# A change to a kernel

A Trainium2 kernel in raw Bass. Each change is traced through the code before it is run; then its result is given, and at the end why.

## The inputs

The reference program's inputs, by name, type and shape:

~~~text
x: float32 [32, 256, 256]
ctx_1024: float32 [32, 77, 256]
mask_1xSxS2_ff0: float32 [1, 256, 77]
g_xattn: float32 [2]
g_ffn: float32 [2]
L0_xattn_kernel_q: float32 [1, 1, 256, 256]
L0_xattn_kernel_k: float32 [1, 1, 256, 256]
L0_xattn_kernel_v: float32 [1, 1, 256, 256]
L0_xattn_bias_q: float32 [256]
L0_xattn_bias_k: float32 [256]
L0_xattn_bias_v: float32 [256]
L0_ffn_k0: bool [512, 1024]
L0_ffn_k1: bool [1024, 1024]
L0_ffn_k2: bool [1024, 256]
L0_ffn_s0: float32 []
L0_ffn_s1: float32 []
L0_ffn_s2: float32 []
L1_xattn_Wq: float32 [256, 256]
L1_xattn_Wkv: float32 [32, 256]
L1_xattn_Wc: float32 [256, 256]
L1_ffn_gate_w: float32 [256, 64]
L1_ffn_shared_gate_w: float32 [256, 1]
L1_ffn_shared_gate_up_w: float32 [256, 1024]
L1_ffn_shared_down_w: float32 [512, 256]
L1_ffn_expert_gate_up_w: float32 [64, 256, 256]
L1_ffn_expert_down_w: float32 [64, 128, 256]
~~~

## The kernel

This version passes the check below. Parts that the changes do not touch are left out, as marked.

~~~python
from contextlib import ExitStack
import numpy as np
import concourse.bass as bass
from concourse import mybir
F32 = mybir.dt.float32
F16 = mybir.dt.float16
BF16 = mybir.dt.bfloat16
I32 = mybir.dt.int32
U32 = mybir.dt.uint32
U8 = mybir.dt.uint8
ALU = mybir.AluOpType
ACT = mybir.ActivationFunctionType
AX = mybir.AxisListType.X
P = 128
NB, S, D = 32, 256, 256
S2 = 77
T2, C2 = S // P, D // P
F = 1024
FK = F // P
H, DH = 16, 16
HC = P // DH
HB = HC // 2
VW = DH + 1
E, IE, IS, CAP, TOPK = 64, 128, 512, 128, 8
SK = IS // P
NT = NB * S
XR = D + E
EPS = 1e-5
WS = 64.0
HS = 1.0 / 32
NEG = -1e30
XD = 4
GUESS = float(0x5F3759DF - (2 ** 23 + 2 ** 31) // 2)
def w(eng, sem, value):
    if isinstance(value, int) and value <= 0:
        return
    eng.wait_ge(sem, value)
class Many:
    def __init__(self, sem, per):
        self.sem, self.per = sem, per
    def nth(self, j, b):
        return b * self.per + j + 1
class Steps:
    def __init__(self, eng, sem, per):
        self.eng, self.sem, self.per = eng, sem, per
    def start(self, b):
        self.base, self.k = b * self.per, 0
# ... lines 48 to 51 left out
    def wait(self):
        self.eng.wait_ge(self.sem, self.base + self.k)
    def end(self):
        assert self.k == self.per, (self.k, self.per)
def build(nc, x, ctxT, maskT, g_xattn, g_ffn, wq0, wk0, wv0, bq0, bk0, bv0, k0, k1, k2, s0, s1, s2,
          wqT1, wkvT1, wcT1, gates_w, sgu_w, sdown_w, egu_w, edown_w, out, xrows, table):
    es = ExitStack()
    with es:
        def sb(name, shape, dt=F32):
            return es.enter_context(nc.sbuf_tensor(name, shape, dt))
        def sem(name):
            return es.enter_context(nc.semaphore(name))
        def sems(name, n):
            return [sem(f"{name}{i}") for i in range(n)]
        def many(name, per):
            return Many(sem(name), per)
        bank = [es.enter_context(nc.psum_tensor(f"bank{i}", [P, 512], F32)) for i in range(2)]
        ps_lg = es.enter_context(nc.psum_tensor("ps_lg", [P, 2, 512], F32))
        ps_pt0 = es.enter_context(nc.psum_tensor("ps_pt0", [P, 512], F32))
        ps_m = es.enter_context(nc.psum_tensor("ps_m", [P, 512], F32))
        ps_tr = es.enter_context(nc.psum_tensor("ps_tr", [P, 512], F32))
        ps_yo = es.enter_context(nc.psum_tensor("ps_yo", [P, 512], F32))
        ps_pt = [ps_pt0, ps_yo]
        ps_turned = [ps_tr, ps_tr, ps_pt0, ps_tr, ps_tr]
        ps_eg = [ps_tr, ps_m]
        def two(ap):
            return ap[:, :].rearrange("p (a n) -> p a n", a=2)
        ident = sb("ident", [P, P])
        ones16 = sb("ones16", [P, P], F16)
# ... lines 81 to 87 left out
        tokf = sb("tokf", [P, T2])
        toki = sb("toki", [P, T2], I32)
        sent = sb("sent", [E, CAP], I32)
        sc = sb("sc", [P, 16])
        G0X, F0, G1X, G1F = (sc[:, i:i + 1] for i in range(4))
        raw = sb("raw", [P, 7])
        tg = sb("tg", [P, 4])
# ... lines 95 to 102 left out
        VN = D + DH
# ... lines 104 to 184 left out
        x4 = sb("x4", [P, T2, D])
        slots_row = sb("slots_row", [E, CAP], I32)
        slots_f = sb("slots_f", [E, CAP])
        ids = sb("ids", [P, E], I32)
        gid = [sb(f"gid{i}", [P, 1], I32) for i in range(XD)]
        aid = [sb(f"aid{i}", [P, 1], I32) for i in range(XD)]
        xg = [sb(f"xg{i}", [P, XR]) for i in range(XD)]
        ew_h = [sb(f"ew{i}_h", [P, 3, D], F16) for i in range(XD)]
        ew_l = [sb(f"ew{i}_l", [P, 3, D], F16) for i in range(XD)]
        ew = [sb(f"ew{i}", [P, 3, D]) for i in range(2)]
        eg_h = [sb(f"eg{i}_h", [P, C2, P], F16) for i in range(2)]
        eg_l = [sb(f"eg{i}_l", [P, C2, P], F16) for i in range(2)]
        eth = [sb(f"eth{i}", [P, P]) for i in range(2)]
        ega = [sb(f"ega{i}", [P, P]) for i in range(2)]
        eac = [sb(f"eac{i}", [P, P]) for i in range(2)]
        ea_h = [sb(f"ea{i}_h", [P, P], F16) for i in range(2)]
        ea_l = [sb(f"ea{i}_l", [P, P], F16) for i in range(2)]
        ewt = [sb(f"ewt{i}", [P, 1]) for i in range(XD)]
        ey = [sb(f"ey{i}", [P, D]) for i in range(2)]
        consts = sem("consts")
        consts2 = sem("consts2")
        split_in, bools_in = sems("split_in", 10), sems("bools_in", 3)
# ... lines 207 to 212 left out
        table_dma = sem("table_dma")
# ... lines 214 to 237 left out
        cp_rdy, pos_ev, slots_ok, scattered, xr_out = (sem(n) for n in ("cp_rdy", "pos_ev", "slots_ok", "scattered", "xr_out"))
        gu_rdy, gu_th, gu_ac, gu_dve = many("gu_rdy", 4), many("gu_th", 4), many("gu_ac", 4), sem("gu_dve")
        ac_hi, ac_lo = many("ac_hi", 4), many("ac_lo", 4)
        dn_rdy, x4_ok, x4_out, tok_ok = sem("dn_rdy"), sem("x4_ok"), sem("x4_out"), sem("tok_ok")
        e_x, e_w = sems("e_x", XD), sems("e_w", 2)
        ids_in, ids_f, ids_t, ids_ok, e_gid, e_aid, e_out = (
            sem(n) for n in ("ids_in", "ids_f", "ids_t", "ids_ok", "e_gid", "e_aid", "e_out"))
        e_wh, e_wl, e_tr, e_trh, e_trl, e_gu, e_th, e_ga = (
            sem(n) for n in ("e_wh", "e_wl", "e_tr", "e_trh", "e_trl", "e_gu", "e_th", "e_ga"))
        e_ac, e_ach, e_acl, e_dn, e_wt, e_y = (sem(n) for n in ("e_ac", "e_ach", "e_acl", "e_dn", "e_wt", "e_y"))
        def each_expert(eng, step):
            for e in range(XD):
                step(e, e)
            with eng.Fori(1, E // XD - 1) as i:
                for u in range(XD):
                    step(i * XD + u, u)
            for e in range(E - XD, E):
                step(e, e % XD)
        def within(e, ahead):
            return not isinstance(e, int) or 0 <= e + ahead < E
        def fold(ap):
# ... lines 259 to 278 left out
        FOR_A, FOR_C, FOR_D = range(0, 5), range(5, 8), range(8, 10)
# ... lines 280 to 284 left out
        def _(sp):
            def load_split(k):
                src, dst = splits[k][:2]
                sp.dma_start(dst, src).then_inc(split_in[k], 16)
# ... lines 289 to 298 left out
            def store_rows(b):
                sp.wait_ge(ch_ok, b + 1)
                sp.wait_ge(ln_nm[3], b + 1)
                sp.dma_start(xrows[bass.ds(b * S, S)].rearrange("(t p) n -> p t n", p=P), xr[:, :, :]).then_inc(xr_out, 16)
            def store_x4(b):
                sp.wait_ge(x4_ok, b + 1)
                sp.dma_start(out[bass.ds(b * S, S)].rearrange("(t p) n -> p t n", p=P), x4[:, :, :]).then_inc(x4_out, 16)
# ... lines 306 to 318 left out
            for k in FOR_C:
                load_split(k)
            sp.wait_ge(consts, 1)
            sp.dma_start(table.rearrange("(e c) o -> e (c o)", c=CAP), sent[:, :]).then_inc(table_dma, 16)
            sp.wait_ge(consts2, 25)
            sp.dma_start(out[NT:NT + CAP], xg[0][:, 0:D]).then_inc(table_dma, 16)
            sp.wait_ge(bools_ok, 1)
            load_split(9)
            sp.wait_ge(bools_ok, 2)
            load_split(8)
            load_x(1)
# ... lines 330 to 343 left out
            for b in range(NB - 4, NB):
                store_x4(b)
                store_rows(b)
            sp.wait_ge(scattered, 16 * T2 * TOPK * NB)
            sp.dma_start(slots_row[:, :], table.rearrange("(e c) o -> e (c o)", c=CAP)).then_inc(ids_in, 16)
            def load_weights(e, u):
                w(sp, e_wl, e - 1)
                sp.dma_start(ew[u % 2][:, 0:2, :], egu_w[bass.ds(e, 1)].rearrange("o (c p) n -> p (o c) n", p=P)).then_inc(e_w[u % 2], 16)
                sp.dma_start(ew[u % 2][:, 2, :], edown_w[bass.ds(e, 1)].rearrange("o p n -> p (o n)")).then_inc(e_w[u % 2], 16)
            each_expert(sp, load_weights)
            sp.wait_ge(e_out, 16 * E)
        @block.gpsimd
        def _(pool):
            g = nc.gpsimd
            g.iota(sent[:, :], pattern=[[1, CAP]], base=NT, channel_multiplier=0).then_inc(consts, 1)
            g.memset(ident[:, :], 0.0).then_inc(consts2, 1)
            g.memset(before16[:, :], 1.0).then_inc(consts2, 1)
            g.memset(row0[:, :], 1.0).then_inc(consts2, 1)
            g.memset(headmask[:, :], 1.0).then_inc(consts2, 1)
# ... lines 363 to 374 left out
            g.iota(iota_k[:, :], pattern=[[1, S2]], base=0, channel_multiplier=0,
                   allow_small_or_imprecise_dtypes=True).then_inc(consts2, 1)
            g.iota(ebase[:, :], pattern=[[-CAP, E]], base=NT, channel_multiplier=0,
                   allow_small_or_imprecise_dtypes=True).then_inc(consts2, 1)
            g.iota(tokf[:, :], pattern=[[P, T2]], base=-S, channel_multiplier=1,
                   allow_small_or_imprecise_dtypes=True).then_inc(consts2, 1)
            g.memset(ones16[:, :], 1.0).then_inc(consts2, 1)
            g.memset(pad_in[:, :], 0.0).then_inc(consts2, 1)
            g.memset(threehalf[:, :], 1.5).then_inc(consts2, 1)
            g.memset(carry[:, :], 0.0).then_inc(consts2, 1)
            g.memset(ctx_h[:, :, :], 0.0).then_inc(consts2, 1)
            g.memset(ctx_l[:, :, :], 0.0).then_inc(consts2, 1)
            for rows in xg:
                g.memset(rows[:, :], 0.0).then_inc(consts2, 1)
            g.memset(vc_h[:, :], 0.0).then_inc(consts2, 1)
            g.memset(vc_l[:, :], 0.0).then_inc(consts2, 1)
            g.memset(pool_pad[:, :], 0.0).then_inc(consts2, 1)
            pool.wait_ge(consts2, 25)
            def plain(site):
                return g.tensor_tensor(pool_pad[:, site:site + 1], pad_in[:, :], pad_in[:, :], ALU.mult)
            def split_ctx(b):
# ... lines 396 to 433 left out
            def keep_x1(b):
                pool.wait_ge(x1_ok, b + 1)
                w(pool, x2_ok, b)
                if not isinstance(b, int):
                    plain(2)
                g.tensor_copy(x1_kept[:, :, :], x1[:, :, :]).then_inc(x1_copied, 1)
# ... lines 440 to 464 left out
            def rows(n, last=False):
                take_ctx(n)
                if not last:
                    split_ctx(n + 1)
                    ln_norm(n + 1)
                take_keys(n)
# ... lines 471 to 475 left out
            rows(1)
            keep_x1(2)
            rows(2)
            pool.wait_ge(table_dma, 32)
            scatter(0)
            keep_x1(3)
            with pool.Fori(3, NB - 1) as n:
# ... lines 483 to 490 left out
            def gather(e, u):
                pool.wait_ge(e_gid, e + 1)
                w(pool, e_tr, e - XD + 1)
                w(pool, e_wt, e - XD + 1)
                if not isinstance(e, int):
                    plain(3).then_inc(pad_ok, 1)
                g.indirect_dma_start(
                    out=xg[u][:, :], out_offset=None, in_=xrows,
                    in_offset=bass.IndirectOffsetOnAxis(ap=gid[u][:, 0:1], axis=0),
                    bounds_check=NT - 1, oob_is_err=False).then_inc(e_x[u], 16)
            def add_out(e, u):
                pool.wait_ge(e_y, e + 1)
                pool.wait_ge(e_aid, e + 1)
                w(pool, e_out, 16 * e)
                if not isinstance(e, int):
                    plain(4).then_inc(pad_ok, 1)
                g.indirect_dma_start(
                    out=out, out_offset=bass.IndirectOffsetOnAxis(ap=aid[u][:, 0:1], axis=0),
                    in_=ey[u % 2][:, :], in_offset=None, bounds_check=NT + CAP - 1, oob_is_err=True,
                    compute_op=ALU.add).then_inc(e_out, 16)
            g.memset(pool_pad[:, 3:5], 0.0).then_inc(pad_ok, 2)
            for e in range(XD - 1):
                gather(e, e)
            def step(e, u):
                if not isinstance(e, int):
                    pool.wait_ge(pad_ok, 2 * (e - XD + 1))
                if within(e, XD - 1):
                    gather(e + XD - 1, (u - 1) % XD)
                if within(e, -1):
                    add_out(e - 1, (u - 1) % XD)
# ... lines 521 to 523 left out
        def _(act):
            a = nc.scalar
            def split_high(ks):
                for k in ks:
# ... lines 528 to 533 left out
                    else:
                        a.activation(hi, landed, ACT.Copy, scale=WS).then_inc(setup_hi, 1)
            split_high(FOR_A)
            act.wait_ge(small_dma, 16 * 9)
            a.activation(tg[:, :], raw[:, 0:4], ACT.Tanh).then_inc(gates_tanh, 1)
            act.wait_ge(consts2, 25)
            def ln_norm(i, b, src, dst):
                act.wait_ge(ln_cf[i], b + 1)
                for t in range(T2):
                    ins = a.activation(dst[:, t, 0:D], src[:, t, :], ACT.Identity, bias=nb[i][:, t:t + 1], scale=rs[i][:, t:t + 1])
                ins.then_inc(ln_nm[i], 1)
# ... lines 545 to 601 left out
            def d_gu(j, b):
                act.wait_ge(gu_rdy.sem, gu_rdy.nth(j, b))
                w(act, gu_ac.sem, gu_ac.nth(j, b - 1))
                a.activation(th[:, j, :], bank[j % 2][:, 0:S], ACT.Tanh, scale=0.5 / WS).then_inc(gu_th.sem, 1)
# ... lines 606 to 609 left out
            def first(n, c, m, d):
                if n is not None:
                    w(act, l1_rdy.sem, l1_rdy.nth(3, n - 1))
                    b_l0(0, n)
                    b_l0(1, n)
                if c is not None:
                    tr_high(2, c, xt_h[2])
                if n is not None:
                    b_l0(2, n)
                    b_l0(3, n)
                if c is not None:
                    c_qp(c)
                if n is not None:
                    b_l1(0, n)
                if c is not None:
                    c_exp(0, c)
                if n is not None:
                    b_l1(1, n)
                for r in range(4):
                    if c is not None:
                        c_pt(2 * r, c)
                        c_pt(2 * r + 1, c)
                        if r < 3:
                            c_exp(r + 1, c)
                    if n is not None and r == 1:
                        b_l1(2, n)
                    if m is not None and r == 1:
                        tr_high(0, m, xt_h[0])
                if n is not None:
                    b_l1(3, n)
            def second(n, c, m, d):
                if m is not None:
                    a_q(m)
                if c is not None:
                    tr_high(4, c, at_h)
                if m is not None:
                    a_kv(m)
                    a_vals(m)
                    a_s(m)
                    a_sv(m)
                if c is not None:
                    w(act, xr_out, 16 * c)
                    ln_norm(3, c, x3, xr)
                    tr_high(3, c, xt_h[3])
                    d_gu(0, c)
                if m is not None:
                    ln_norm(1, m, x1, xn[1])
                if c is not None:
                    d_gu(1, c)
                if m is not None:
                    tr_high(1, m, xt_h[1])
                if c is not None:
                    d_ac(0, c)
                    d_ac(1, c)
                    d_gu(2, c)
                    d_route(c)
                    d_gu(3, c)
                    d_ac(2, c)
                    d_ac(3, c)
                if n is not None:
                    ln_norm(2, n, x2, xn[2])
# ... lines 671 to 685 left out
            first(None, NB - 1, None, NB - 2)
            second(None, NB - 1, None, NB - 2)
            first(None, None, None, NB - 1)
            def split_weights(e, u):
                act.wait_ge(e_w[u % 2], (e - u % 2) * 16 + 32)
                w(act, e_dn, e - XD + 1)
                a.activation(ew_h[u][:, :, :], ew[u % 2][:, :, :], ACT.Copy, scale=WS).then_inc(e_wh, 1)
            def rows_high(e, u):
                act.wait_ge(e_tr, e + 1)
                w(act, e_gu, e - 1)
                a.activation(eg_h[u % 2][:, :, :], ps_eg[u % 2][:, 0:D].rearrange("p (c n) -> p c n", c=C2), ACT.Copy).then_inc(e_trh, 1)
            def expert(e, u):
                if within(e, 1):
                    rows_high(e + 1, (u + 1) % XD)
                act.wait_ge(e_gu, e + 1)
                w(act, e_ga, e - 1)
                a.activation(eth[u % 2][:, :], bank[u % 2][:, 0:P], ACT.Tanh, scale=0.5 / WS).then_inc(e_th, 1)
                act.wait_ge(e_ac, e + 1)
                w(act, e_dn, e - 1)
                a.activation(ea_h[u % 2][:, :], eac[u % 2][:, :], ACT.Copy).then_inc(e_ach, 1)
                if within(e, 2):
                    split_weights(e + 2, (u + 2) % XD)
            split_weights(0, 0)
            split_weights(1, 1)
            rows_high(0, 0)
            each_expert(act, expert)
        @block.tensor
        def _(pe):
            mm = nc.tensor.matmul
            def three(out_, parts, start=True, stop=True):
                seq = [(sh, mh) for sh, sl, mh, ml in parts] + [(sh, ml) for sh, sl, mh, ml in parts] \
                    + [(sl, mh) for sh, sl, mh, ml in parts]
                for i, (s_, m_) in enumerate(seq):
                    ins = mm(out_, s_, m_, start=(start and i == 0), stop=(stop and i == len(seq) - 1))
                return ins
# ... lines 721 to 865 left out
            def d_gu(j, b):
                if j < 2:
                    w(pe, l1_lo.sem, l1_lo.nth(2 + j, b + 1 if not isinstance(b, int) else min(b + 1, NB - 1)))
                else:
                    pe.wait_ge(gu_ac.sem, gu_ac.nth(j - 2, b))
                for i in range(2):
                    m = i * SK + j
                    ins = three(two(bank[j % 2])[:, i, :],
                                [(gu_h[:, c, m * P:(m + 1) * P], gu_l[:, c, m * P:(m + 1) * P], xt_h[3][:, c, :], xt_l[3][:, c, :]) for c in range(C2)])
                ins.then_inc(gu_rdy.sem, 1)
# ... lines 876 to 951 left out
            def second(n, c, m, d):
                if m is not None:
                    if c is not None:
                        pe.wait_ge(z_ok.sem, z_ok.nth(3, c))
                        pe.wait_ge(pt_lo_ok.sem, pt_lo_ok.nth(6, c))
                    a_q(m)
                if c is not None:
                    if d is not None:
                        pe.wait_ge(pos_ev, d + 1)
                    c_att(c)
                if m is not None:
                    a_kv(m)
                    a_vals(m)
                if c is not None:
                    c_wc(c)
                if m is not None:
                    a_s(m)
                if n is not None:
                    b_l2(0, n)
                if m is not None:
                    a_sv(m)
                if n is not None:
                    b_l2(1, n)
                if c is not None:
                    pe.wait_ge(tr_lo[4], c + 1)
                    transposes(3, c, xr)
                    if m is not None:
                        pe.wait_ge(vp_ev, m + 1)
                    d_route(c)
                    d_gu(0, c)
                    d_gu(1, c)
                if m is not None:
                    if c is not None:
                        pe.wait_ge(tr_lo[3], c + 1)
                    else:
                        pe.wait_ge(tr_lo[0], m + 1)
                    transposes(1, m, xn[1])
                if c is not None:
                    d_gu(2, c)
                    d_gu(3, c)
            pe.wait_ge(consts2, 25)
            pe.wait_ge(setup_lo, 5)
            first(None, None, 0, None)
            second(None, None, 0, None)
# ... lines 996 to 1013 left out
            pe.wait_ge(tr_lo[3], NB)
            pe.wait_ge(pos_ev, NB)
            pe.wait_ge(gu_ac.sem, gu_ac.nth(3, NB - 1))
            pe.wait_ge(ids_f, 1)
            nc.tensor.transpose(ps_yo[:, 0:E], slots_f[:, :], ident[0:E, 0:E]).then_inc(ids_t, 1)
            def rows_turned(e, u):
                pe.wait_ge(e_x[u], (e - u) * (16 // XD) + 16)
                w(pe, e_trl, e - 1)
                for c in range(C2):
                    ins = nc.tensor.transpose(ps_eg[u % 2][:, c * P:(c + 1) * P], xg[u][:, c * P:(c + 1) * P], ident[:, :])
                ins.then_inc(e_tr, 1)
            def down(e, u):
                pe.wait_ge(e_acl, e + 1)
                w(pe, e_y, e - 1)
                three(ps_lg[:, u % 2, 0:D], [(ea_h[u % 2][:, :], ea_l[u % 2][:, :], ew_h[u][:, 2, :], ew_l[u][:, 2, :])]).then_inc(e_dn, 1)
            def expert(e, u):
                if within(e, 1):
                    rows_turned(e + 1, (u + 1) % XD)
                pe.wait_ge(e_trl, e + 1)
                pe.wait_ge(e_wl, e + 1)
                w(pe, e_ac, e - 1)
                for g_ in range(2):
                    cc = slice(g_ * IE, (g_ + 1) * IE)
                    ins = three(bank[u % 2][:, g_ * P:(g_ + 1) * P],
                                [(ew_h[u][:, c, cc], ew_l[u][:, c, cc], eg_h[u % 2][:, c, :], eg_l[u % 2][:, c, :]) for c in range(C2)])
                ins.then_inc(e_gu, 1)
                if within(e, -1):
                    down(e - 1, (u - 1) % XD)
            rows_turned(0, 0)
            each_expert(pe, expert)
            down(E - 1, (E - 1) % XD)
        @block.vector
        def _(dve):
            v = nc.vector
            ln_chain = [Steps(dve, ln_dve[i], 10 if i else 3) for i in range(4)]
            def plain(site):
                v.memset(dve_pad[:, site:site + 1], 0.0)
# ... lines 1051 to 1064 left out
            def do(ins):
                setup.did(ins)
            def fold_gates():
# ... lines 1068 to 1082 left out
                do(v.tensor_scalar(G1X, tg[:, 1:2], 1 / WS, None, ALU.mult))
                do(v.tensor_scalar(G1F, tg[:, 3:4], 0.5 / WS, None, ALU.mult))
                do(v.tensor_scalar(sc[:, 6:7], sg[:, 1:2], 2.0 * HS, None, ALU.mult))
                do(v.tensor_scalar(sc[:, 7:8], tg[:, 3:4], 1 / WS, None, ALU.mult))
                setup.wait()
            def from_bools(k):
                dve.wait_ge(bools_in[k], 16)
                if k == 0:
                    do(v.tensor_tensor(wb0[:, :, :], byte_rows(0)[:, 0:C2, :], byte_rows(0)[:, C2:4, :], ALU.subtract))
                    setup.wait()
                    ins = v.tensor_scalar(wb0[:, :, :], wb0[:, :, :], sg[:, 0:1], None, ALU.mult)
                    setup.end()
                elif k == 1:
                    ins = v.tensor_scalar(wb1[:, :, :], byte_rows(1), 0.5, sc[:, 6:7], ALU.subtract, ALU.mult)
                else:
                    ins = v.tensor_scalar(wb2[:, :, :], byte_rows(2), 2.0, 1.0, ALU.mult, ALU.subtract)
                ins.then_inc(bools_ok, 1)
# ... lines 1100 to 1143 left out
            def tr_low(i, b, lo, hi):
                dve.wait_ge(tr_hi[i], b + 1)
                v.tensor_tensor(lo[:, :, :], two(ps_turned[i]), hi[:, :, :], ALU.subtract).then_inc(tr_lo[i], 1)
# ... lines 1147 to 1288 left out
            def d_gu(j, b):
                dve.wait_ge(gu_th.sem, gu_th.nth(j, b))
                two_ = two(bank[j % 2])
                v.scalar_tensor_tensor(ga[:, j, :], th[:, j, :], 1.0, two_[:, 0, :], ALU.add, ALU.mult).then_inc(gu_dve, 1)
                dve.wait_ge(gu_dve, 4 * b + j + 1)
                v.scalar_tensor_tensor(ac[:, j, :], ga[:, j, :], 0.5 / (WS * WS), two_[:, 1, :], ALU.mult, ALU.mult).then_inc(gu_ac.sem, 1)
# ... lines 1295 to 1305 left out
            def first(n, c, m, d):
                if n is not None:
                    b_l0(0, n)
                    b_l0(1, n)
                if c is not None:
                    tr_low(2, c, xt_l[2], xt_h[2])
                if n is not None:
                    b_l0(2, n)
                    b_l0(3, n)
                if c is not None:
                    c_qp(c)
                if c is not None:
                    c_argmax(c)
                if d is not None:
                    d_x4(d)
                if c is not None:
                    c_counts(c)
                if d is not None:
                    d_choose(d)
                if n is not None:
                    b_l1(0, n)
                if c is not None:
                    c_max(0, c)
                if m is not None:
                    ln_first(m)
                if n is not None:
                    b_l1(1, n)
                for r in range(4):
                    if m is not None and r == 2:
                        tr_low(0, m, xt_l[0], xt_h[0])
                    if c is not None:
                        if r < 3:
                            c_max(r + 1, c)
                        c_pt(2 * r, c)
                        c_pt(2 * r + 1, c)
                    if n is not None and r == 1:
                        b_l1(2, n)
                    if c is not None:
                        c_norm(r, c)
                    if d is not None and r == 2:
                        d_pos(d)
                if n is not None:
                    b_l1(3, n)
                if d is not None:
                    d_slots(d)
            def second(n, c, m, d):
                if c is not None:
                    tr_low(4, c, at_l, at_h)
                if m is not None:
                    a_v(m)
                if c is not None:
                    c_x3(c)
                    ln_sums(3, c, x3, x3_ok)
                    ln_guess(3)
                if m is not None:
                    a_l(m)
                if c is not None:
                    ln_coef(3)
                def beside_second_norm():
                    parts = []
                    if c is not None:
                        parts.append(lambda: tr_low(3, c, xt_l[3], xt_h[3]))
                    if n is not None:
                        parts.append(lambda: b_x2(n))
                        parts.append(lambda: ln_sums(2, n, x2, x2_ok))
                    return parts
                if m is not None:
                    a_x1(m)
                    ln_sums(1, m, x1, x1_ok)
                    ln_guess(1)
                    ln_coef(1, beside_second_norm())
                else:
                    for part in beside_second_norm():
                        part()
                if c is not None:
                    d_gu(0, c)
                if n is not None:
                    ln_guess(2)
                if c is not None:
                    d_gu(1, c)
                if m is not None:
                    tr_low(1, m, xt_l[1], xt_h[1])
                if c is not None:
                    d_max(c)
                    d_ac(0, c)
                beside = [] if c is None else [lambda: d_gu(2, c), lambda: d_ac(1, c), lambda: d_gu(3, c)]
                if n is not None:
                    ln_coef(2, beside)
                else:
                    for part in beside:
                        part()
                if c is not None:
                    d_ac(2, c)
                    d_ac(3, c)
            ln_first(0)
            split_low(FOR_A)
            fold_gates()
            from_bools(0)
            from_bools(1)
            dve.wait_ge(consts2, 25)
            tr_low(0, 0, xt_l[0], xt_h[0])
            second(None, None, 0, None)
            from_bools(2)
# ... lines 1409 to 1421 left out
            first(None, NB - 1, None, NB - 2)
            second(None, NB - 1, None, NB - 2)
            first(None, None, None, NB - 1)
            dve.wait_ge(ids_in, 16)
            v.tensor_copy(slots_f[:, :], slots_row[:, :]).then_inc(ids_f, 1)
            dve.wait_ge(ids_t, 1)
            v.tensor_copy(ids[:, :], ps_yo[:, 0:E]).then_inc(ids_ok, 1)
            dve.wait_ge(ids_ok, 1)
            def gather_ids(e, u):
                w(dve, e_tr, e - XD + 1)
                v.tensor_copy(gid[u][:, :], ids[:, bass.ds(e, 1)]).then_inc(e_gid, 1)
            def split_weights(e, u):
                dve.wait_ge(e_wh, e + 1)
                v.scalar_tensor_tensor(ew_l[u][:, :, :], ew[u % 2][:, :, :], WS, ew_h[u][:, :, :], ALU.mult, ALU.subtract).then_inc(e_wl, 1)
            def rows_low(e, u):
                dve.wait_ge(e_trh, e + 1)
                v.tensor_scalar(ewt[u][:, :], xg[u][:, bass.ds(D + e, 1)], sc[:, 7:8], None, ALU.mult).then_inc(e_wt, 1)
                v.tensor_tensor(eg_l[u % 2][:, :, :], ps_eg[u % 2][:, 0:D].rearrange("p (c n) -> p c n", c=C2), eg_h[u % 2][:, :, :],
                                ALU.subtract).then_inc(e_trl, 1)
            def weighted(e, u):
                dve.wait_ge(e_wt, e + 1)
                dve.wait_ge(e_dn, e + 1)
                w(dve, e_out, 16 * (e - 1))
                v.tensor_copy(aid[u][:, :], ids[:, bass.ds(e, 1)]).then_inc(e_aid, 1)
                v.tensor_scalar(ey[u % 2][:, :], ps_lg[:, u % 2, 0:D], ewt[u][:, 0:1], None, ALU.mult).then_inc(e_y, 1)
            def expert(e, u):
                if within(e, XD - 1):
                    gather_ids(e + XD - 1, (u - 1) % XD)
                if within(e, 1):
                    rows_low(e + 1, (u + 1) % XD)
                dve.wait_ge(e_th, e + 1)
                v.scalar_tensor_tensor(ega[u % 2][:, :], eth[u % 2][:, :], 1.0, bank[u % 2][:, 0:P], ALU.add, ALU.mult).then_inc(e_ga, 1)
                dve.wait_ge(e_ga, e + 1)
                v.scalar_tensor_tensor(eac[u % 2][:, :], ega[u % 2][:, :], 0.5 / (WS * WS), bank[u % 2][:, P:2 * P], ALU.mult, ALU.mult).then_inc(e_ac, 1)
                if within(e, -1):
                    weighted(e - 1, (u - 1) % XD)
                dve.wait_ge(e_ach, e + 1)
                v.tensor_tensor(ea_l[u % 2][:, :], eac[u % 2][:, :], ea_h[u % 2][:, :], ALU.subtract).then_inc(e_acl, 1)
                if within(e, 2):
                    split_weights(e + 2, (u + 2) % XD)
            for e in range(XD - 1):
                gather_ids(e, e)
            split_weights(0, 0)
            split_weights(1, 1)
            rows_low(0, 0)
            each_expert(dve, expert)
            weighted(E - 1, (E - 1) % XD)
def kernel(**inputs):
    from concourse import bacc as _bacc
    from concourse.bass_utils import run_bass_kernel_spmd as _run
# ... lines 1472 to 1488 left out
    for name, v in f.items():
        v = np.ascontiguousarray(v)
        arrays[f"in_{name}"] = v
        args.append(nc.dram_tensor(f"in_{name}", v.shape, mybir.dt.from_np(v.dtype), kind="ExternalInput").ap())
    out = nc.dram_tensor("out_0", [NT + CAP, D], F32, kind="ExternalOutput").ap()
    xrows = nc.dram_tensor("xrows", [NT, XR], F32, kind="Internal").ap()
    table = nc.dram_tensor("table", [E * CAP, 1], I32, kind="Internal").ap()
    build(nc, *args, out, xrows, table)
# ... lines 1497 to 1499 left out
~~~

## The check

Each version is built for the chip and then run in the instruction-level simulator with its race detector on. The run must end, and the outputs must be finite and agree with the reference within bounds. A version can fail by a data race, a semaphore race, a deadlock, NaN or inf, wrong values, a read of memory that it has not written, or a refusal by the build. The simulator fills memory that was never written with NaN and refuses most reads of bytes that still belong to an earlier tile. The race detector takes semaphore waits and drains, with what follows from them, as order. Queue order serves between TensorE's matmuls and transposes, except in the row-tile case below; on another engine it does not order a compute instruction's write after an earlier compute instruction's read, whatever the distance. It also counts as data races, when nothing orders them, two engines on one PSUM bank and 32-partition quadrant, reads included; two matmuls from different row tiles of one tiling mode into one bank and quadrant; and two Pool instructions in which different Q7 cores both read or both write the same 16 partitions, the cores being counted from each operand's start partition. A wait on an engine's compute instruction covers its earlier compute instructions. Most reads of SBUF or PSUM bytes last written under another tensor's name are refused, padding included.

## Change 1, to the kernel above

~~~diff
--- before.py
+++ after.py
@@ -74,6 +74,7 @@
         ps_pt = [ps_pt0, ps_yo]
         ps_turned = [ps_tr, ps_tr, ps_pt0, ps_tr, ps_tr]
         ps_eg = [ps_tr, ps_m]
+        ps_row, ps_carried = ps_pt0, ps_yo
         def two(ap):
             return ap[:, :].rearrange("p (a n) -> p a n", a=2)
         ident = sb("ident", [P, P])
@@ -88,6 +89,7 @@
         tokf = sb("tokf", [P, T2])
         toki = sb("toki", [P, T2], I32)
         sent = sb("sent", [E, CAP], I32)
+        spare = sb("spare", [P, 2])
         sc = sb("sc", [P, 16])
         G0X, F0, G1X, G1F = (sc[:, i:i + 1] for i in range(4))
         raw = sb("raw", [P, 7])
@@ -185,22 +187,22 @@
         x4 = sb("x4", [P, T2, D])
         slots_row = sb("slots_row", [E, CAP], I32)
         slots_f = sb("slots_f", [E, CAP])
-        ids = sb("ids", [P, E], I32)
+        slots_h, slots_l = sb("slots_h", [P, CAP], F16), sb("slots_l", [P, CAP], F16)
+        ident16 = sb("ident16", [P, P], F16)
+        ids, idsf = sb("ids", [P, E], I32), sb("idsf", [P, E])
         gid = [sb(f"gid{i}", [P, 1], I32) for i in range(XD)]
         aid = [sb(f"aid{i}", [P, 1], I32) for i in range(XD)]
         xg = [sb(f"xg{i}", [P, XR]) for i in range(XD)]
-        ew_h = [sb(f"ew{i}_h", [P, 3, D], F16) for i in range(XD)]
-        ew_l = [sb(f"ew{i}_l", [P, 3, D], F16) for i in range(XD)]
-        ew = [sb(f"ew{i}", [P, 3, D]) for i in range(2)]
-        eg_h = [sb(f"eg{i}_h", [P, C2, P], F16) for i in range(2)]
-        eg_l = [sb(f"eg{i}_l", [P, C2, P], F16) for i in range(2)]
+        ew = [sb(f"ew{i}", [P, 3, D]) for i in range(XD)]
+        eg = [sb(f"eg{i}", [P, C2, P]) for i in range(2)]
         eth = [sb(f"eth{i}", [P, P]) for i in range(2)]
         ega = [sb(f"ega{i}", [P, P]) for i in range(2)]
         eac = [sb(f"eac{i}", [P, P]) for i in range(2)]
-        ea_h = [sb(f"ea{i}_h", [P, P], F16) for i in range(2)]
-        ea_l = [sb(f"ea{i}_l", [P, P], F16) for i in range(2)]
         ewt = [sb(f"ewt{i}", [P, 1]) for i in range(XD)]
-        ey = [sb(f"ey{i}", [P, D]) for i in range(2)]
+        ey0 = [sb(f"ey0{i}", [P, D]) for i in range(2)]
+        ey = [sb(f"ey{i}", [P, D]) for i in range(XD)]
+        same = [sb(f"same{i}", [P, P]) for i in range(2)]
+        moved = [sb(f"moved{i}", [P, 1]) for i in range(2)]
         consts = sem("consts")
         consts2 = sem("consts2")
         split_in, bools_in = sems("split_in", 10), sems("bools_in", 3)
@@ -239,14 +241,16 @@
         gu_rdy, gu_th, gu_ac, gu_dve = many("gu_rdy", 4), many("gu_th", 4), many("gu_ac", 4), sem("gu_dve")
         ac_hi, ac_lo = many("ac_hi", 4), many("ac_lo", 4)
         dn_rdy, x4_ok, x4_out, tok_ok = sem("dn_rdy"), sem("x4_ok"), sem("x4_out"), sem("tok_ok")
-        e_x, e_w = sems("e_x", XD), sems("e_w", 2)
-        ids_in, ids_f, ids_t, ids_ok, e_gid, e_aid, e_out = (
-            sem(n) for n in ("ids_in", "ids_f", "ids_t", "ids_ok", "e_gid", "e_aid", "e_out"))
-        e_wh, e_wl, e_tr, e_trh, e_trl, e_gu, e_th, e_ga = (
-            sem(n) for n in ("e_wh", "e_wl", "e_tr", "e_trh", "e_trl", "e_gu", "e_th", "e_ga"))
-        e_ac, e_ach, e_acl, e_dn, e_wt, e_y = (sem(n) for n in ("e_ac", "e_ach", "e_acl", "e_dn", "e_wt", "e_y"))
-        def each_expert(eng, step):
-            for e in range(XD):
+        e_x, e_w, e_out = sems("e_x", XD), sems("e_w", XD), sems("e_out", 2)
+        ids_in, ids_f, ids_t, ids_ok, e_gid, e_aid = (
+            sem(n) for n in ("ids_in", "ids_f", "ids_t", "ids_ok", "e_gid", "e_aid"))
+        e_tr, e_eg, e_gu, e_th, e_ga, e_ac, e_dn, e_wt, e_y0 = (
+            sem(n) for n in ("e_tr", "e_eg", "e_gu", "e_th", "e_ga", "e_ac", "e_dn", "e_wt", "e_y0"))
+        e_row, e_same, e_moved, e_cr, e_y = (sem(n) for n in ("e_row", "e_same", "e_moved", "e_cr", "e_y"))
+        def outs(e, u):
+            return 8 * (e - u % 2) + 16
+        def each_expert(eng, step, start=0):
+            for e in range(start, XD):
                 step(e, e)
             with eng.Fori(1, E // XD - 1) as i:
                 for u in range(XD):
@@ -320,8 +324,9 @@
                 load_split(k)
             sp.wait_ge(consts, 1)
             sp.dma_start(table.rearrange("(e c) o -> e (c o)", c=CAP), sent[:, :]).then_inc(table_dma, 16)
-            sp.wait_ge(consts2, 25)
-            sp.dma_start(out[NT:NT + CAP], xg[0][:, 0:D]).then_inc(table_dma, 16)
+            sp.wait_ge(consts2, 26)
+            for k in range(3):
+                sp.dma_start(out[NT + k * CAP:NT + (k + 1) * CAP], xg[0][:, 0:D]).then_inc(table_dma, 16)
             sp.wait_ge(bools_ok, 1)
             load_split(9)
             sp.wait_ge(bools_ok, 2)
@@ -344,14 +349,19 @@
             for b in range(NB - 4, NB):
                 store_x4(b)
                 store_rows(b)
-            sp.wait_ge(scattered, 16 * T2 * TOPK * NB)
-            sp.dma_start(slots_row[:, :], table.rearrange("(e c) o -> e (c o)", c=CAP)).then_inc(ids_in, 16)
             def load_weights(e, u):
-                w(sp, e_wl, e - 1)
-                sp.dma_start(ew[u % 2][:, 0:2, :], egu_w[bass.ds(e, 1)].rearrange("o (c p) n -> p (o c) n", p=P)).then_inc(e_w[u % 2], 16)
-                sp.dma_start(ew[u % 2][:, 2, :], edown_w[bass.ds(e, 1)].rearrange("o p n -> p (o n)")).then_inc(e_w[u % 2], 16)
-            each_expert(sp, load_weights)
-            sp.wait_ge(e_out, 16 * E)
+                w(sp, e_dn, e - XD + 1)
+                sp.dma_start(ew[u][:, 0:2, :], egu_w[bass.ds(e, 1)].rearrange("o (c p) n -> p (o c) n", p=P)).then_inc(e_w[u], 16)
+                sp.dma_start(ew[u][:, 2, :], edown_w[bass.ds(e, 1)].rearrange("o p n -> p (o n)")).then_inc(e_w[u], 16)
+            def load_slots():
+                sp.wait_ge(scattered, 16 * T2 * TOPK * NB)
+                sp.dma_start(slots_row[:, :], table.rearrange("(e c) o -> e (c o)", c=CAP)).then_inc(ids_in, 16)
+            for e in range(XD):
+                load_weights(e, e)
+            load_slots()
+            each_expert(sp, load_weights, XD)
+            for par in range(2):
+                sp.wait_ge(e_out[par], outs(E - 2 + par, par))
         @block.gpsimd
         def _(pool):
             g = nc.gpsimd
@@ -378,6 +388,8 @@
                    allow_small_or_imprecise_dtypes=True).then_inc(consts2, 1)
             g.iota(tokf[:, :], pattern=[[P, T2]], base=-S, channel_multiplier=1,
                    allow_small_or_imprecise_dtypes=True).then_inc(consts2, 1)
+            g.iota(spare[:, :], pattern=[[CAP, 2]], base=NT + CAP, channel_multiplier=1,
+                   allow_small_or_imprecise_dtypes=True).then_inc(consts2, 1)
             g.memset(ones16[:, :], 1.0).then_inc(consts2, 1)
             g.memset(pad_in[:, :], 0.0).then_inc(consts2, 1)
             g.memset(threehalf[:, :], 1.5).then_inc(consts2, 1)
@@ -389,7 +401,7 @@
             g.memset(vc_h[:, :], 0.0).then_inc(consts2, 1)
             g.memset(vc_l[:, :], 0.0).then_inc(consts2, 1)
             g.memset(pool_pad[:, :], 0.0).then_inc(consts2, 1)
-            pool.wait_ge(consts2, 25)
+            pool.wait_ge(consts2, 26)
             def plain(site):
                 return g.tensor_tensor(pool_pad[:, site:site + 1], pad_in[:, :], pad_in[:, :], ALU.mult)
             def split_ctx(b):
@@ -476,7 +488,7 @@
             rows(1)
             keep_x1(2)
             rows(2)
-            pool.wait_ge(table_dma, 32)
+            pool.wait_ge(table_dma, 64)
             scatter(0)
             keep_x1(3)
             with pool.Fori(3, NB - 1) as n:
@@ -501,13 +513,14 @@
             def add_out(e, u):
                 pool.wait_ge(e_y, e + 1)
                 pool.wait_ge(e_aid, e + 1)
-                w(pool, e_out, 16 * e)
+                if within(e, -2):
+                    pool.wait_ge(e_out[u % 2], outs(e, u) - 16)
                 if not isinstance(e, int):
                     plain(4).then_inc(pad_ok, 1)
                 g.indirect_dma_start(
                     out=out, out_offset=bass.IndirectOffsetOnAxis(ap=aid[u][:, 0:1], axis=0),
-                    in_=ey[u % 2][:, :], in_offset=None, bounds_check=NT + CAP - 1, oob_is_err=True,
-                    compute_op=ALU.add).then_inc(e_out, 16)
+                    in_=ey[u][:, :], in_offset=None, bounds_check=NT + 3 * CAP - 1, oob_is_err=True,
+                    compute_op=ALU.add).then_inc(e_out[u % 2], 16)
             g.memset(pool_pad[:, 3:5], 0.0).then_inc(pad_ok, 2)
             for e in range(XD - 1):
                 gather(e, e)
@@ -536,7 +549,7 @@
             split_high(FOR_A)
             act.wait_ge(small_dma, 16 * 9)
             a.activation(tg[:, :], raw[:, 0:4], ACT.Tanh).then_inc(gates_tanh, 1)
-            act.wait_ge(consts2, 25)
+            act.wait_ge(consts2, 26)
             def ln_norm(i, b, src, dst):
                 act.wait_ge(ln_cf[i], b + 1)
                 for t in range(T2):
@@ -686,29 +699,26 @@
             first(None, NB - 1, None, NB - 2)
             second(None, NB - 1, None, NB - 2)
             first(None, None, None, NB - 1)
-            def split_weights(e, u):
-                act.wait_ge(e_w[u % 2], (e - u % 2) * 16 + 32)
-                w(act, e_dn, e - XD + 1)
-                a.activation(ew_h[u][:, :, :], ew[u % 2][:, :, :], ACT.Copy, scale=WS).then_inc(e_wh, 1)
-            def rows_high(e, u):
+            def rows_copy(e, u):
                 act.wait_ge(e_tr, e + 1)
                 w(act, e_gu, e - 1)
-                a.activation(eg_h[u % 2][:, :, :], ps_eg[u % 2][:, 0:D].rearrange("p (c n) -> p c n", c=C2), ACT.Copy).then_inc(e_trh, 1)
+                a.activation(eg[u % 2][:, :, :], ps_eg[u % 2][:, 0:D].rearrange("p (c n) -> p c n", c=C2), ACT.Copy).then_inc(e_eg, 1)
+            def weighted(e, u):
+                act.wait_ge(e_dn, e + 1)
+                act.wait_ge(e_wt, e + 1)
+                w(act, e_y, e - 1)
+                a.activation(ey0[u % 2][:, :], ps_lg[:, u % 2, 0:D], ACT.Copy, scale=ewt[u][:, 0:1]).then_inc(e_y0, 1)
             def expert(e, u):
                 if within(e, 1):
-                    rows_high(e + 1, (u + 1) % XD)
+                    rows_copy(e + 1, (u + 1) % XD)
                 act.wait_ge(e_gu, e + 1)
                 w(act, e_ga, e - 1)
-                a.activation(eth[u % 2][:, :], bank[u % 2][:, 0:P], ACT.Tanh, scale=0.5 / WS).then_inc(e_th, 1)
-                act.wait_ge(e_ac, e + 1)
-                w(act, e_dn, e - 1)
-                a.activation(ea_h[u % 2][:, :], eac[u % 2][:, :], ACT.Copy).then_inc(e_ach, 1)
-                if within(e, 2):
-                    split_weights(e + 2, (u + 2) % XD)
-            split_weights(0, 0)
-            split_weights(1, 1)
-            rows_high(0, 0)
+                a.activation(eth[u % 2][:, :], bank[u % 2][:, 0:P], ACT.Tanh, scale=0.5).then_inc(e_th, 1)
+                if within(e, -1):
+                    weighted(e - 1, (u - 1) % XD)
+            rows_copy(0, 0)
             each_expert(act, expert)
+            weighted(E - 1, (E - 1) % XD)
         @block.tensor
         def _(pe):
             mm = nc.tensor.matmul
@@ -989,7 +999,7 @@
                 if c is not None:
                     d_gu(2, c)
                     d_gu(3, c)
-            pe.wait_ge(consts2, 25)
+            pe.wait_ge(consts2, 26)
             pe.wait_ge(setup_lo, 5)
             first(None, None, 0, None)
             second(None, None, 0, None)
@@ -1014,34 +1024,54 @@
             pe.wait_ge(tr_lo[3], NB)
             pe.wait_ge(pos_ev, NB)
             pe.wait_ge(gu_ac.sem, gu_ac.nth(3, NB - 1))
-            pe.wait_ge(ids_f, 1)
+            pe.wait_ge(ids_f, 2)
             nc.tensor.transpose(ps_yo[:, 0:E], slots_f[:, :], ident[0:E, 0:E]).then_inc(ids_t, 1)
             def rows_turned(e, u):
                 pe.wait_ge(e_x[u], (e - u) * (16 // XD) + 16)
-                w(pe, e_trl, e - 1)
+                w(pe, e_eg, e - 1)
                 for c in range(C2):
                     ins = nc.tensor.transpose(ps_eg[u % 2][:, c * P:(c + 1) * P], xg[u][:, c * P:(c + 1) * P], ident[:, :])
                 ins.then_inc(e_tr, 1)
+            def ids_across(e, u):
+                if within(e, -1) and isinstance(e, int):
+                    w(pe, e_same, e - 1)
+                for half in (slots_h, slots_l):
+                    ins = mm(ps_row[:, 0:CAP], ident16[:, bass.ds(e, 1)].to_broadcast([P, P]), half[:, :],
+                             start=(half is slots_h), stop=(half is slots_l))
+                ins.then_inc(e_row, 1)
+            def gate_up(e, u):
+                pe.wait_ge(e_eg, e + 1)
+                pe.wait_ge(e_w[u], (e - u) * (32 // XD) + 32)
+                w(pe, e_ac, e - 1)
+                for g_ in range(2):
+                    for c in range(C2):
+                        ins = mm(bank[u % 2][:, g_ * P:(g_ + 1) * P], ew[u][:, c, g_ * IE:(g_ + 1) * IE], eg[u % 2][:, c, :],
+                                 start=(c == 0), stop=(c == C2 - 1))
+                ins.then_inc(e_gu, 1)
             def down(e, u):
-                pe.wait_ge(e_acl, e + 1)
-                w(pe, e_y, e - 1)
-                three(ps_lg[:, u % 2, 0:D], [(ea_h[u % 2][:, :], ea_l[u % 2][:, :], ew_h[u][:, 2, :], ew_l[u][:, 2, :])]).then_inc(e_dn, 1)
+                pe.wait_ge(e_ac, e + 1)
+                w(pe, e_y0, e - 1)
+                mm(ps_lg[:, u % 2, 0:D], eac[u % 2][:, :], ew[u][:, 2, :], start=True, stop=True).then_inc(e_dn, 1)
+            def carried(e, u):
+                pe.wait_ge(e_same, e + 1 if within(e, 1) else e)
+                pe.wait_ge(e_y, e)
+                mm(ps_carried[:, 0:D], same[u % 2][:, :], ey[(u - 1) % XD][:, :], start=True, stop=True).then_inc(e_cr, 1)
             def expert(e, u):
                 if within(e, 1):
                     rows_turned(e + 1, (u + 1) % XD)
-                pe.wait_ge(e_trl, e + 1)
-                pe.wait_ge(e_wl, e + 1)
-                w(pe, e_ac, e - 1)
-                for g_ in range(2):
-                    cc = slice(g_ * IE, (g_ + 1) * IE)
-                    ins = three(bank[u % 2][:, g_ * P:(g_ + 1) * P],
-                                [(ew_h[u][:, c, cc], ew_l[u][:, c, cc], eg_h[u % 2][:, c, :], eg_l[u % 2][:, c, :]) for c in range(C2)])
-                ins.then_inc(e_gu, 1)
+                gate_up(e, u)
                 if within(e, -1):
                     down(e - 1, (u - 1) % XD)
+                if within(e, -2):
+                    carried(e - 1, (u - 1) % XD)
+                if within(e, 1):
+                    ids_across(e + 1, (u + 1) % XD)
             rows_turned(0, 0)
+            pe.wait_ge(ids_f, 4)
+            pe.wait_ge(ids_ok, 1)
             each_expert(pe, expert)
             down(E - 1, (E - 1) % XD)
+            carried(E - 1, (E - 1) % XD)
         @block.vector
         def _(dve):
             v = nc.vector
@@ -1083,7 +1113,7 @@
                 do(v.tensor_scalar(G1X, tg[:, 1:2], 1 / WS, None, ALU.mult))
                 do(v.tensor_scalar(G1F, tg[:, 3:4], 0.5 / WS, None, ALU.mult))
                 do(v.tensor_scalar(sc[:, 6:7], sg[:, 1:2], 2.0 * HS, None, ALU.mult))
-                do(v.tensor_scalar(sc[:, 7:8], tg[:, 3:4], 1 / WS, None, ALU.mult))
+                do(v.tensor_copy(sc[:, 7:8], tg[:, 3:4]))
                 setup.wait()
             def from_bools(k):
                 dve.wait_ge(bools_in[k], 16)
@@ -1402,7 +1432,7 @@
             fold_gates()
             from_bools(0)
             from_bools(1)
-            dve.wait_ge(consts2, 25)
+            dve.wait_ge(consts2, 26)
             tr_low(0, 0, xt_l[0], xt_h[0])
             second(None, None, 0, None)
             from_bools(2)
@@ -1422,50 +1452,67 @@
             first(None, NB - 1, None, NB - 2)
             second(None, NB - 1, None, NB - 2)
             first(None, None, None, NB - 1)
+            v.tensor_copy(ident16[:, :], ident[:, :])
+            v.memset(slots_h[:, :], 0.0)
+            v.memset(slots_l[:, :], 0.0).then_inc(ids_f, 1)
             dve.wait_ge(ids_in, 16)
             v.tensor_copy(slots_f[:, :], slots_row[:, :]).then_inc(ids_f, 1)
+            dve.wait_ge(ids_f, 1)
+            v.tensor_copy(slots_h[0:E, :], slots_row[:, :]).then_inc(ids_f, 1)
+            dve.wait_ge(ids_f, 3)
+            v.tensor_tensor(slots_l[0:E, :], slots_f[:, :], slots_h[0:E, :], ALU.subtract).then_inc(ids_f, 1)
             dve.wait_ge(ids_t, 1)
-            v.tensor_copy(ids[:, :], ps_yo[:, 0:E]).then_inc(ids_ok, 1)
+            v.tensor_copy(ids[:, :], ps_yo[:, 0:E])
+            v.tensor_copy(idsf[:, :], ps_yo[:, 0:E]).then_inc(ids_ok, 1)
             dve.wait_ge(ids_ok, 1)
             def gather_ids(e, u):
                 w(dve, e_tr, e - XD + 1)
                 v.tensor_copy(gid[u][:, :], ids[:, bass.ds(e, 1)]).then_inc(e_gid, 1)
-            def split_weights(e, u):
-                dve.wait_ge(e_wh, e + 1)
-                v.scalar_tensor_tensor(ew_l[u][:, :, :], ew[u % 2][:, :, :], WS, ew_h[u][:, :, :], ALU.mult, ALU.subtract).then_inc(e_wl, 1)
-            def rows_low(e, u):
-                dve.wait_ge(e_trh, e + 1)
+            def match(e, u):
+                dve.wait_ge(e_row, e)
+                w(dve, e_cr, e - 2)
+                v.tensor_scalar(same[u % 2][:, :], ps_row[:, 0:CAP], idsf[:, bass.ds(e - 1, 1)], None, ALU.is_equal).then_inc(e_same, 1)
+            def weight(e, u):
+                dve.wait_ge(e_tr, e + 1)
                 v.tensor_scalar(ewt[u][:, :], xg[u][:, bass.ds(D + e, 1)], sc[:, 7:8], None, ALU.mult).then_inc(e_wt, 1)
-                v.tensor_tensor(eg_l[u % 2][:, :, :], ps_eg[u % 2][:, 0:D].rearrange("p (c n) -> p c n", c=C2), eg_h[u % 2][:, :, :],
-                                ALU.subtract).then_inc(e_trl, 1)
-            def weighted(e, u):
-                dve.wait_ge(e_wt, e + 1)
-                dve.wait_ge(e_dn, e + 1)
-                w(dve, e_out, 16 * (e - 1))
-                v.tensor_copy(aid[u][:, :], ids[:, bass.ds(e, 1)]).then_inc(e_aid, 1)
-                v.tensor_scalar(ey[u % 2][:, :], ps_lg[:, u % 2, 0:D], ewt[u][:, 0:1], None, ALU.mult).then_inc(e_y, 1)
+            def targets(e, u):
+                dve.wait_ge(e_same, e + 1)
+                v.tensor_reduce(moved[u % 2][:, :], same[(u + 1) % 2][:, :], AX, ALU.max).then_inc(e_moved, 1)
+                if within(e, -XD):
+                    dve.wait_ge(e_out[u % 2], outs(e, u) - 32)
+                dve.wait_ge(e_moved, e + 1)
+                v.tensor_scalar(aid[u][:, :], moved[u % 2][:, :], spare[:, u % 2:u % 2 + 1], idsf[:, bass.ds(e, 1)], ALU.mult, ALU.max).then_inc(e_aid, 1)
+            def summed(e, u):
+                dve.wait_ge(e_y0, e + 1)
+                if within(e, -XD):
+                    dve.wait_ge(e_out[u % 2], outs(e, u) - 32)
+                if within(e, -1):
+                    dve.wait_ge(e_cr, e)
+                    v.tensor_tensor(ey[u][:, :], ey0[u % 2][:, :], ps_carried[:, 0:D], ALU.add).then_inc(e_y, 1)
+                else:
+                    v.tensor_copy(ey[u][:, :], ey0[u % 2][:, :]).then_inc(e_y, 1)
             def expert(e, u):
+                if within(e, -1):
+                    match(e, u)
                 if within(e, XD - 1):
                     gather_ids(e + XD - 1, (u - 1) % XD)
                 if within(e, 1):
-                    rows_low(e + 1, (u + 1) % XD)
+                    weight(e + 1, (u + 1) % XD)
+                if within(e, -1):
+                    targets(e - 1, (u - 1) % XD)
                 dve.wait_ge(e_th, e + 1)
                 v.scalar_tensor_tensor(ega[u % 2][:, :], eth[u % 2][:, :], 1.0, bank[u % 2][:, 0:P], ALU.add, ALU.mult).then_inc(e_ga, 1)
                 dve.wait_ge(e_ga, e + 1)
-                v.scalar_tensor_tensor(eac[u % 2][:, :], ega[u % 2][:, :], 0.5 / (WS * WS), bank[u % 2][:, P:2 * P], ALU.mult, ALU.mult).then_inc(e_ac, 1)
+                v.scalar_tensor_tensor(eac[u % 2][:, :], ega[u % 2][:, :], 0.5, bank[u % 2][:, P:2 * P], ALU.mult, ALU.mult).then_inc(e_ac, 1)
                 if within(e, -1):
-                    weighted(e - 1, (u - 1) % XD)
-                dve.wait_ge(e_ach, e + 1)
-                v.tensor_tensor(ea_l[u % 2][:, :], eac[u % 2][:, :], ea_h[u % 2][:, :], ALU.subtract).then_inc(e_acl, 1)
-                if within(e, 2):
-                    split_weights(e + 2, (u + 2) % XD)
+                    summed(e - 1, (u - 1) % XD)
             for e in range(XD - 1):
                 gather_ids(e, e)
-            split_weights(0, 0)
-            split_weights(1, 1)
-            rows_low(0, 0)
+            weight(0, 0)
             each_expert(dve, expert)
-            weighted(E - 1, (E - 1) % XD)
+            summed(E - 1, (E - 1) % XD)
+            dve.wait_ge(e_out[1], outs(E - 1, 3) - 32)
+            v.tensor_copy(aid[(E - 1) % XD][:, :], ids[:, E - 1:E]).then_inc(e_aid, 1)
 def kernel(**inputs):
     from concourse import bacc as _bacc
     from concourse.bass_utils import run_bass_kernel_spmd as _run
@@ -1490,7 +1537,7 @@
         v = np.ascontiguousarray(v)
         arrays[f"in_{name}"] = v
         args.append(nc.dram_tensor(f"in_{name}", v.shape, mybir.dt.from_np(v.dtype), kind="ExternalInput").ap())
-    out = nc.dram_tensor("out_0", [NT + CAP, D], F32, kind="ExternalOutput").ap()
+    out = nc.dram_tensor("out_0", [NT + 3 * CAP, D], F32, kind="ExternalOutput").ap()
     xrows = nc.dram_tensor("xrows", [NT, XR], F32, kind="Internal").ap()
     table = nc.dram_tensor("table", [E * CAP, 1], I32, kind="Internal").ap()
     build(nc, *args, out, xrows, table)
~~~

### Trace

1. Hunks in order.
 - PSUM aliases: `ps_row` is `ps_pt0`, `ps_carried` is `ps_yo`.
 - SBUF: fp16 high and low expert tensors go. `ew` becomes four fp32 slots, `eg` fp32, `ey` four slots. New: `spare`, `slots_h/l`, `ident16`, `idsf`, `ey0`, `same`, `moved`.
 - Semaphores: `e_w` becomes 4 and `e_out` becomes 2; split semaphores give way to `e_eg`, `e_y0`, `e_row`, `e_same`, `e_moved`, `e_cr`; `outs` and `start=` are new.
 - SP: three zero blocks into `out`, four weight loads before `load_slots`, final waits per parity.
 - Pool: `spare` iota, 26 instead of 25, `table_dma` 64, `add_out` two deep.
 - ACT: `rows_copy` and `weighted`. PE: fp32 matmuls, `ids_across`, `carried`. DVE: `match`, `weight`, `targets`, `summed`. `out` grows to NT+3*CAP rows.

2. Constants. One added iota makes `consts2` 26, and all printed waits say 26. `table_dma` receives 1+3 DMAs, so 64, the value Pool waits for. Zeros come from `xg[0]` after its memset, and the gather into `xg[0]` follows that 64.

3. Space per partition. Removed: 6144+6144+6144+2048+1024+2048 = 23552 bytes. Added: `ew` 12288, `eg` 2048, `ey0` 2048, `ey` 4096, `same` 1024, `slots_h/l` 512, `ident16` 256, `idsf` 256, and a few bytes for `moved` and `spare`: about 22550. Use falls. Semaphores rise by 3 net; the total is partly unseen.

4. Slot setup on DVE. Are the unticked copy and memset ordered? `v.memset(slots_l[:, :], 0.0).then_inc(ids_f, 1)` follows them, and `dve.wait_ge(ids_f, 1)` covers earlier work before `slots_h[0:E]` is rewritten. The subtraction waits for 3, so `slots_f` and `slots_h` are complete. PE takes 2 for `slots_f` and 4 before `ids_across`, which also covers `ident16`. Rows 64..127 of the halves are zero, so no NaN meets a zero weight. Ids reach 8319; fp16 rounds to a multiple of 8 there, and `slots_l` holds the small remainder exactly.

5. Old PSUM users. `ps_yo` holds transposed ids; both copies precede `ids_ok`, and PE waits for it before experts. For `ps_pt0`, `ids_f` 4 follows all of DVE's phase-one work, and the printed `tr_lo[3]` wait also stands behind ACT's `tr_hi[3]`. Bodies of c_pt, d_pos and d_route are left out.

6. `ps_row` has one buffer. `ids_across` waits only when `isinstance(e, int)`. Does the loop overwrite a row still being read? In PE `expert(4)`, `carried(3)` comes first and waits `e_same` >= 4. `match(4)` is the fourth increment and reads id row 4. Only then is row 5 written. Expert 1 has no `carried`, but `ids_across(2)` is an int and waits for 1. At the tail `carried(62)` waits 63, and `carried(63)` waits 63 by its `else e`; `e_same` ends at 63.

7. `same`. `match(e)` writes `same[e%2]` with partition p being slot p of e-1 and column c being slot c of e. As stationary operand in `carried(e)` this sums over p and lands at slot c: the right orientation. Overwrite: `w(dve, e_cr, e - 2)` protects PE's read; `targets(e-1)` reads the same tile on DVE, and `dve.wait_ge(e_moved, e + 1)` in it closes that read. `moved` is read by the aid instruction; the `e_ga` wait in that expert comes from a later DVE instruction and covers it.

8. Deadlock around the carry. DVE expert 2: `match(2)` needs `e_row` 2, issued in PE expert 1. `carried(1)` in PE expert 2 needs `e_same` 2 and `e_y` 1; `summed(0)` in DVE expert 1 needs `e_y0` 1, from ACT expert 1, from `down(0)` in PE expert 1. `summed(1)` then needs `e_cr` 1. A middle trip repeats it: `carried(e-1)` needs `match(e)` and `summed(e-2)`, both ahead of `summed(e-1)`. No cycle.

9. Removed split waits. `eac` is now read by PE: writing at e needs `down(e-2)`. `summed(e-2)` waited `e_y0` e-1, whose ACT producer waited `e_dn` e-1. `ewt[u]`: `weight(e+1)` follows `summed(e-2)`, later than `weighted(e-3)`. `eg`: `w(act, e_gu, e - 1)`. `ps_lg`: `w(pe, e_y0, e - 1)`. `ps_carried`: `pe.wait_ge(e_y, e)`. `ey0`: `w(act, e_y, e - 1)`. Banks: `e_ac` e-1, with ACT's tanh behind it.

10. Weights. For u=0, e=0 waits 32 and e=4 waits 64. `load_weights(4)` waits `e_dn` 1, so the previous reads and wait on that semaphore are past. `range(4, 4)` is empty, the loop covers 4..59, the tail 60..63.

11. `e_out` counts. `outs` gives 16 for e=0 and 1, 32 for e=2 and 3, 512 for 62 and 63. Add 4 waits 32, that is add 2. `targets(4)` and `summed(4)` wait 16, that is add 0. In the first loop trip e-1 is 3: the expression gives 0, trivially met. The last `aid` copy waits 480, thirty odd adds, up to 59. `ey[u]` is also read by `carried(e-3)`; `summed(e)` waited `e_cr` e.

12. Two accumulating adds in flight. The Trainium skill's DMA page warns that an accumulate's read and write of the same bytes are not held together against another DMA. Do e-1 and e share rows? A slot of e-1 whose id occurs in e gets `moved` = 1, and `spare` (8320 or more) wins the max over an id of at most 8319. Even and odd spare blocks differ: 8320..8447 and 8448..8575. Equal sentinels match too and move. e and e-2 are ordered by the parity wait. The rows are disjoint, and `bounds_check=NT + 3 * CAP - 1` admits 8575. How the detector sizes an indirect write is not printed.

13. Values. Weights lose the factor 64: tanh scale 0.5, product factor 0.5, `sc[:, 7:8]` without 1/WS. All three agree. A token in consecutive experts is carried at each link and added to its own row once, at its chain's end.

14. Operands. `same` and `ey` are both fp32; `ident16` and the halves both fp16. VectorE has one PSUM input per instruction; starts are partition 0. Register-offset pointer scalars and stationary column are new uses; no printed line forbids them.

15. Forecast: a pass. The riskiest access is add e beside add e-1 into `out`; the `ALU.mult, ALU.max` line in `targets` makes their rows disjoint. Remaining doubt lies in a detector coarser than rows and in builder rules for the new register-offset operands.

Verdict before the run: it passes the check (chance of passing: 77 in 100).

### Result

The version passed the check.

## Why change 1 passed

A near version failed with a data race:

~~~text
PsumBankConflict: PSUM bank conflict (core 0): Activation READ(ps_lg) and the earlier PE WRITE(ps_lg) both use PSUM bank 3, partitions 0-31, and nothing orders them: the earlier instruction is PE instruction #17342 and engine Activation is only synchronized with PE instructions through #17341.
Prior Instruction I-5110 :  PE Matmult wait:S[e_y]>=1 out=[dt.float32@ps_lg_set+768:[[1024, 128], [1, 256]]] in=[dt.float32@ey0_set:[[256, 128], [1, 256]], dt.float32@same1_set:[[128, 128], [1, 128]]] start_tensor_calc=True stop_tensor_calc=True tile_size=(128, 128) tile_position=(0, 0)  update:S[e_cr]++1
[cut]
~~~

From that version to this one (the hunks that bear on the fault; 3 others are left out):

~~~diff
--- before.py
+++ after.py
@@ -75,5 +75,5 @@
         ps_turned = [ps_tr, ps_tr, ps_pt0, ps_tr, ps_tr]
         ps_eg = [ps_tr, ps_m]
-        ps_row = [ps_pt0, ps_yo]
+        ps_row, ps_carried = ps_pt0, ps_yo
         def two(ap):
             return ap[:, :].rearrange("p (a n) -> p a n", a=2)
@@ -1053,11 +1054,10 @@
                 mm(ps_lg[:, u % 2, 0:D], eac[u % 2][:, :], ew[u][:, 2, :], start=True, stop=True).then_inc(e_dn, 1)
             def carried(e, u):
-                pe.wait_ge(e_same, e)
+                pe.wait_ge(e_same, e + 1 if within(e, 1) else e)
                 pe.wait_ge(e_y, e)
-                mm(ps_lg[:, u % 2, D:2 * D], same[u % 2][:, :], ey[(u - 1) % XD][:, :], start=True, stop=True).then_inc(e_cr, 1)
+                mm(ps_carried[:, 0:D], same[u % 2][:, :], ey[(u - 1) % XD][:, :], start=True, stop=True).then_inc(e_cr, 1)
             def expert(e, u):
                 if within(e, 1):
                     rows_turned(e + 1, (u + 1) % XD)
-                    ids_across(e + 1, (u + 1) % XD)
                 gate_up(e, u)
                 if within(e, -1):
@@ -1487,5 +1489,5 @@
                 if within(e, -1):
                     dve.wait_ge(e_cr, e)
-                    v.tensor_tensor(ey[u][:, :], ey0[u % 2][:, :], ps_lg[:, u % 2, D:2 * D], ALU.add).then_inc(e_y, 1)
+                    v.tensor_tensor(ey[u][:, :], ey0[u % 2][:, :], ps_carried[:, 0:D], ALU.add).then_inc(e_y, 1)
                 else:
                     v.tensor_copy(ey[u][:, :], ey0[u % 2][:, :]).then_inc(e_y, 1)
~~~

The easiest place to break was the bank that `carried` writes. Here it is `ps_yo`, by `ps_row, ps_carried = ps_pt0, ps_yo`. In the expert phase only `carried` writes that bank and only `summed` reads it. `pe.wait_ge(e_y, e)` puts each write after the previous read; `dve.wait_ge(e_cr, e)` puts each read after its write.

The near version wrote `ps_lg[:, u % 2, D:2 * D]`. The message's `ps_lg_set+768` is 512 + 256, so parity 1, upper half; with `same1` and `ey0` that is `carried(1)`. Its bank 3 also holds `ps_lg[:, 1, 0:D]`. The Activation read is likely `weighted(1)`, whose `act.wait_ge(e_dn, e + 1)` reaches only `down(1)`, likely #17341; `carried` is #17342, the next PE instruction. The columns are disjoint, but the rule goes by bank and quadrant, as the check, the message and the Trainium skill's PSUM page all state.

Giving `ps_yo` to `carried` leaves one bank for the id row. `pe.wait_ge(e_same, e + 1 if within(e, 1) else e)` holds that: `carried(3)` waits for 4, so `match(4)` has read its row before `ids_across(5)` writes.

The trace in hindsight. The forecast was right. Steps 6 and 9 decided it: the single `ps_row`, and the waits for `ps_lg` and `ps_carried`. Recounted: 23552 bytes removed and 22544 added, 3 more semaphores, 64, 8320 to 8575, 480 for thirty odd adds. 

Step 5 rested partly on left-out bodies; its `tr_lo[3]` itself reads `ps_tr`, since `ps_turned[3]` is `ps_tr`, but a wait on it stands behind ACT's `tr_hi[3]` and so also covers whatever ACT did with `ps_pt0` before that, as the step says. Step 15 ranked the paired adds into `out` as riskiest and never asked whether `carried` shares a bank with `weighted`, which is where the near version broke.

The pass settles both doubts of step 15 for this checker: the paired adds are not flagged, and the register-offset operands build. Neither was run on a chip.

To carry over. When a new matmul output is placed in free columns of a PSUM bank, check that every other engine's access to that bank and quadrant either waits past the new write or is itself waited for before that write; a wait past only the matmul whose columns it reads does not order it after a later write.
